# A change to a kernel

A Trainium2 kernel in raw Bass. Each change is traced through the code before it is run; then its result is given, and at the end why.

## The inputs

From the reference program:

~~~python
kernel_name = 'mk_adaln_d2_jaxref_r8_8cc295'
~~~

The reference program's inputs, by name, type and shape:

~~~text
L0_attn_x: float32 [8, 512, 128]
L0_attn_W_qkv_v: float32 [32, 128]
L0_attn_W_qkv_u: float32 [384, 32]
L0_attn_W_o_v: float32 [32, 128]
L0_attn_W_o_u: float32 [128, 32]
L0_ffn_w_gate: float32 [352, 128]
L0_ffn_w_up: float32 [352, 128]
L0_ffn_w_down: float32 [128, 352]
L0_c: float32 [8, 128]
L0_wmod: float32 [128, 768]
L1_attn_Wq: float32 [128, 1024]
L1_attn_Wk: float32 [128, 1024]
L1_attn_Wv: float32 [128, 1024]
L1_attn_Wo: float32 [1024, 128]
L1_attn_Kq: float32 [16, 64, 64]
L1_attn_Kk: float32 [16, 64, 64]
L1_ffn_Wg: float32 [128, 8]
L1_ffn_W11: float32 [8, 128, 256]
L1_ffn_W12: float32 [8, 128, 256]
L1_ffn_W2: float32 [8, 256, 128]
L1_c: float32 [8, 128]
L1_wmod: float32 [128, 768]
~~~

## The kernel

This version passes the check below. Parts that the changes do not touch are left out, as marked.

~~~python
import numpy as np
import concourse.bass as bass
from concourse import mybir
from concourse.alu_op_type import AluOpType as ALU
from contextlib import ExitStack
F32 = mybir.dt.float32
BF16 = mybir.dt.bfloat16
I32 = mybir.dt.int32
U32 = mybir.dt.uint32
ACT = mybir.ActivationFunctionType
AX = mybir.AxisListType
P = 128
B, T, C = 8, 512, 128
NT = T // P
H0, D0, R0 = 16, 8, 32
NG = H0 // 4
UNITS = NG * NT
# ... lines 18 to 20 left out
H1, D1, F1 = 16, 64, 128
VW = D1 + 1
I1, E1 = 256, 8
EPS_LN, EPS_F, EPS_K, EPS_Q = 1e-5, 1e-12, 1e-8, 1e-12
# ... lines 25 to 30 stand in the diff
    g0_ready s1_ps s1_red nm_ready nmT_ps s2_ps exp_done pv_done ot_ready oT_ps y_ready yT_ps yT_ready
    u2_ps u2_ready at_ps
    var_f rstd_f hq_ready hqT_ps hqT_ready gu_ps sg_ready hh_ready hq2_ready hdT_ps hdT_ready dn_ps dn_added
    cols_a var_a rstd_a xn_a hT_ps_a hT_a g1_ready f_ps d_ready e_ready r_ready n_ready feat_ready v_ready
    tq_ps tq_ready tk_ps tk_ready a_ps am_ready o_ps kv_ps yl_ready kvs_ready wt_ps wt_ready wo_ps wo_added
    cols_m var_m rstd_m xn_m hT_ps_m hT_m lg_ps lm_ready le_ready gv_ps sm_ready fu_ready ex_ps ex_read
# ... lines 37 to 88 stand in the diff
        do("out0", l0, l1 is not None)
def ffn_phase(do, m, f, q):
    if m is not None:
        do("norm_m", m)
    if f is not None:
        do("norm_f", f)
    if m is not None:
        do("turn_m", m)
    if f is not None:
        do("quant_x", f)
    if m is not None:
        do("router", m)
# ... lines 101 to 108 left out
        if f is not None and e in (1, 3):
            do("quant_h", f, e // 2)
        if f is not None and e in (2, 4):
# ... lines 112 to 115 left out
        if f is not None and e in (5, 6):
# ... lines 117 to 120 left out
def whole(round_end, do, loop):
# ... lines 122 to 127 left out
        attention_phase(do, b, b + 1)
        ffn_phase(do, b, b + 1, b + 2)
        round_end(b + 3, True)
# ... lines 131 to 141 stand in the diff
        def sb(name, shape, dt=F32):
            return ctx.enter_context(nc.sbuf_tensor(name, shape, dt))
        def dram(name, shape, dt=F32):
            return nc.dram_tensor(name, shape, dt, kind="Internal").ap()
        def sem(name):
            return ctx.enter_context(nc.semaphore(name))
        S = {name: sem(name) for name in WITHIN}
# ... lines 149 to 154 left out
        mod_rows, mod_out, mod_cols, dve_step = sem("mod_rows"), sem("mod_out"), sem("mod_cols"), S["dve_step"]
        bank = [ctx.enter_context(nc.psum_tensor(f"bank{i}", [P, 512], F32)) for i in range(8)]
        ident, identb = sb("ident", [P, P]), sb("identb", [P, P], BF16)
# ... lines 158 to 162 left out
        hTa = sb("hTa", [P, T])
# ... lines 164 to 171 left out
        QS, KS = sb("QS", [P, H0, T], BF16), sb("KS", [P, H0, T], BF16)
        VA = sb("VA", [P, NT, H0, 32])
        NM, NMB, NMT = sb("NM", [P, NT * H0]), sb("NMB", [P, 2 * NT * H0], BF16), sb("NMT", [P, P], BF16)
        OT = sb("OT", [P, T])
        den = sb("den", [P, NT, 4])
        Y = sb("Y", [P, NT, C])
        amax, scale, inv = sb("amax", [P, 44]), sb("scale", [P, 44]), sb("inv", [P, 44])
        wqf, wkf, wv1 = sb("wqf", [P, H1 * D1]), sb("wkf", [P, H1 * D1]), sb("wv1", [P, H1 * D1])
# ... lines 180 to 184 left out
        fsum, frec = sb("fsum", [P, 2, 16]), sb("frec", [P, 2, 16])
        VB = sb("VB", [P, 2, H1, VW])
        KVS = sb("KVS", [P, H1, VW])
        z1 = sb("z1", [P, 4])
# ... lines 189 to 192 left out
        arena = sb("arena", [P, 18432])
        QF = arena[:, 0:4096].rearrange("p (b h f) -> p b h f", b=2, h=H1)
        KF = arena[:, 4096:8192].rearrange("p (b h f) -> p b h f", b=2, h=H1)
# ... lines 196 to 198 left out
        YL = arena[:, 11264:13312].rearrange("p (b h d) -> p b h d", b=2, h=H1)
        YLT = arena[:, 13312:14336].rearrange("p (c t) -> p c t", c=8)
        PT = arena[:, 14336:18432].rearrange("p (b j t) -> p b j t", b=2, j=4)
# ... lines 202 to 256 left out
        turns += [(raw[:, h * D1:(h + 1) * D1], rawT[:, s, h], P, D1)
                  for s, raw in enumerate((raw_q, raw_k)) for h in range(H1)]
        NPLAIN = len(turns)
# ... lines 260 to 267 stand in the diff
                sp.dma_start(dst, src).then_inc(w_in, 16)
            sp.wait_ge(mod_rows, 12)
            sp.dma_start(mod_d, modr[:, :, :]).then_inc(mod_out, 16)
# ... lines 271 to 273 left out
            def mod_row(n, l):
                return mod_d.rearrange("b k c -> b (k c)")[n if isinstance(n, slice) else bass.ds(n, 1),
                                                           6 * C * l:6 * C * (l + 1)].broadcast_to([P, 6 * C])
# ... lines 277 to 281 left out
            def split(n, beside):
# ... lines 283 to 285 left out
                sp.dma_start(QS[MROW:MROW + 2, :, :].rearrange("p h t -> p (h t)"),
                             QS[64:66, :, :].rearrange("p h t -> p (h t)")).then_inc(S["stack_in"], 16)
                wait_run("parts_out", n, 32)
                for s, (stack, copies) in enumerate(((QS, COPIES_Q), (KS, COPIES_K))):
                    for r, part in enumerate(copies):
                        sp.dma_start(stack[D0 * r:D0 * (r + 1), :, :],
                                     parts_d[s, part].rearrange("h d t -> d h t")).then_inc(S["stack_in"], 16)
            def gates0(n):
                sp.wait_ge(rounds_done, n + 1)
                sp.dma_start(rows0[:, :, :].rearrange("p k c -> p (k c)"), mod_row(n, 0)).then_inc(S["rows0_in"], 16)
            def gates1(n):
                sp.wait_ge(rounds_done, n + 2)
                sp.dma_start(rows1[:, :, :].rearrange("p k c -> p (k c)"), mod_row(n, 1)).then_inc(S["rows1_in"], 16)
            def maxima_turn(n):
# ... lines 300 to 302 left out
                for i in range(NT):
                    sp.dma_start(QS[MROW:MROW + 2, :, i * P:(i + 1) * P], nm_d[:, i]).then_inc(S["nm_in"], 16)
# ... lines 305 to 307 left out
            own = dict(load_q=load_q, split=split, gates0=gates0, gates1=gates1, maxima_turn=maxima_turn, finish=finish)
# ... lines 309 to 312 left out
        def _(pool):
            done = [0]
            def step(ins):
                done[0] += 1
                ins.then_inc(pool_step, 1)
                pool.wait_ge(pool_step, done[0])
# ... lines 319 to 323 left out
            step(nc.gpsimd.affine_select(out=ident[:, :], in_=ident[:, :], compare_op=ALU.not_equal, fill=1.0,
# ... lines 325 to 327 left out
            nc.gpsimd.tensor_copy(identb[:, :], ident[:, :]).then_inc(consts, 1)
            pool.wait_ge(consts, 8)
            def wait(name, k):
                pool.wait_ge(S[name], k)
            def wait_run(name, n, k):
                pool.wait_ge(S[name], n * PER[name] + k)
            def power(kind):
                def run(n, *beside):
# ... lines 336 to 351 stand in the diff
            whole(round_end, lambda name, *k: own[name](*k) if name in own else None, pool.Fori(0, B - 1))
        @block.scalar
        def _(act):
            act.wait_ge(w_in, 16 * len(loads))
            nc.scalar.activation(raw_c, raw_c, ACT.Silu).then_inc(silu_c, 1)
            for n, (src, dst, k, m) in enumerate(turns):
                act.wait_ge(set_ps, n + 1)
                nc.scalar.copy(dst, bank[n % 8][0:m, 0:k]).then_inc(set_ev, 1)
            n = len(turns)
            for w in (wqf, wkf):
                for g in range(2):
                    act.wait_ge(set_ps, n + 1)
                    nc.scalar.copy(w[:, g * 512:(g + 1) * 512], bank[n % 8][:, :]).then_inc(set_ev, 1)
                    n += 1
            def wait(name, k):
                act.wait_ge(S[name], k)
            def wait_run(name, n, k):
                act.wait_ge(S[name], n * PER[name] + k)
            def modulated(kind, dst, src, c, s):
                def run(n, *beside):
                    wait(f"cols_{kind}", 1)
                    wait(f"hT_ps_{kind}", 1)
                    nc.scalar.activation(dst, src, ACT.Identity, scale=cols[kind][:, c:c + 1],
                                         bias=cols[kind][:, s:s + 1]).then_inc(S[f"hT_{kind}"], 1)
                return run
            def low_rank(n, beside):
                wait("u_ps", 1)
                nc.scalar.copy(uT, bank[7][0:R0, :]).then_inc(S["u_ready"], 1)
            def qkv(n, beside):
                for s in range(2):
                    wait("qk_ps", s + 1)
                    nc.scalar.copy(parts[:, 3 * s, :], bank[5 + s][:, :]).then_inc(S["hi_ready"], 1)
# ... lines 384 to 399 stand in the diff
                wait("u2_ps", 1)
                nc.scalar.copy(U2, bank[6][0:R0, :]).then_inc(S["u2_ready"], 1)
            def quant_x(n):
                wait("hqT_ps", 1)
                nc.scalar.copy(hqT, bank[7][:, :]).then_inc(S["hqT_ready"], 1)
            def gate_up(n, i):
# ... lines 406 to 409 left out
            def down(n, j, beside):
                wait("hdT_ps", j + 1)
                if j >= 2:
# ... lines 413 to 428 stand in the diff
            def turn_k(n, k):
                wait("tk_ps", k + 1)
                nc.scalar.copy(TK[:, k % 2], bank[1][:, :].rearrange("p (h t) -> p h t", h=4)).then_inc(S["tk_ready"], 1)
            def project(n, i):
                for r in range(2):
                    wait("wt_ps", 2 * i + r + 1)
                    nc.scalar.copy(YLT[:, 4 * r:4 * r + 4, :], bank[1][:, :].rearrange("p (k t) -> p k t", k=4)).then_inc(S["wt_ready"], 1)
            def router(n):
                wait("lm_ready", 1)
                nc.scalar.activation(lg[:, :, :], lg[:, :, :], ACT.Exp).then_inc(S["le_ready"], 1)
            def gate_value(n, u):
                wait("gv_ps", u + 1)
                if u >= 2:
                    wait("fu_ready", u - 1)
                nc.scalar.activation(SGM[:, u % 2, :], bank[2 * (u % 2)][:, :], ACT.Silu).then_inc(S["sm_ready"], 1)
# ... lines 444 to 458 stand in the diff
                return steps[0]
            def step(ins):
                dve.wait_ge(dve_step, mark(ins))
            def wait(name, k):
                dve.wait_ge(S[name], k)
            def wait_run(name, n, k):
                dve.wait_ge(S[name], n * PER[name] + k)
            def quantize(src, dst, n, nb, scratch):
                qv, qc, qt = (t[0:n, 0:nb * BLK].rearrange("p (b k) -> p b k", k=BLK) for t in scratch)
                wide = lambda t: t[0:n, 0:nb].unsqueeze(2).broadcast_to([n, nb, BLK])
# ... lines 469 to 478 left out
            nc.vector.memset(QS[32:64, :, :], 0.0).then_inc(consts, 1)
            nc.vector.memset(QS[64:128, :, :], 0.0).then_inc(consts, 1)
            nc.vector.memset(KS[32:64, :, :], 1.0).then_inc(consts, 1)
            nc.vector.memset(KS[64:128, :, :], 0.0).then_inc(consts, 1)
            nc.vector.memset(VB[:, :, :, :], 1.0).then_inc(consts, 1)
# ... lines 484 to 486 left out
            nc.vector.memset(VA[:, :, :, D0:D0 + 1], 1.0).then_inc(consts, 1)
# ... lines 488 to 494 left out
            for l in range(2):
                dve.wait_ge(set_ps, last + 3 * l + 2)
                for j in range(6):
                    src = bank[2 * l + j // 4][0:B, (j % 4) * C:(j % 4 + 1) * C]
                    dst = modr[:, 6 * l + j, :]
                    if j in (GA, GB):
# ... lines 501 to 504 left out
                        nc.vector.scalar_tensor_tensor(dst, dst, 0.25, sgn, ALU.max, ALU.mult).then_inc(mod_rows, 1)
                        dve.wait_ge(mod_rows, 6 * l + j + 1)
                    else:
                        nc.vector.tensor_scalar(dst, src, 1.0 if j in (CA, CB) else 0.0, None, ALU.add).then_inc(mod_rows, 1)
                dve.wait_ge(set_ps, last + 3 * l + 3)
                pc = bank[4 + l][:, 0:6 * B].rearrange("p (j b) -> p j b", j=6)
                for j in range(6):
                    nc.vector.tensor_scalar(modT[:, 0:B, 6 * l + j], pc[:, j, :], 1.0 if j in (CA, CB) else 0.0, None,
                                            ALU.add).then_inc(mod_cols, 1)
            dve.wait_ge(mod_cols, 12)
            dve.wait_ge(consts, 8)
            def normed(kind, x, dst, n):
                if kind != "f":
                    nc.vector.tensor_copy(cols[kind][:, :], modT[:, bass.ds(n, 1), :].rearrange("p o k -> p (o k)")).then_inc(S[f"cols_{kind}"], 1)
                for i in range(NT):
                    m = mark(nc.vector.bn_stats(stats[kind][:, i, :], x[:, i, :]))
                dve.wait_ge(dve_step, m)
                for i in range(NT):
                    m = mark(nc.vector.bn_aggr(mv[kind][:, i, :], stats[kind][:, i, :]))
                dve.wait_ge(dve_step, m)
                nc.vector.tensor_scalar(var[kind][:, :], mv[kind][:, :, 1], EPS_LN, None, ALU.add).then_inc(S[f"var_{kind}"], 1)
            def scaled(kind, x, dst, n):
                wait(f"rstd_{kind}", 1)
                for i in range(NT):
                    ins = nc.vector.tensor_scalar(dst[:, i, :], x[:, i, :], mv[kind][:, i, 0:1], rstd[kind][:, i:i + 1],
                                                  ALU.subtract, ALU.mult)
                    if kind != "f":
                        ins.then_inc(S[f"xn_{kind}"], 1)
                    else:
                        m = mark(ins)
                if kind == "f":
                    dve.wait_ge(dve_step, m)
            wide = lambda rows, r, n, k: rows[0:n, r, :].unsqueeze(1).broadcast_to([n, k, C])
            def norm_q(n, beside):
                wait_run("x_in", n, 16)
                normed("q", xin, xn[:, 0], n)
            def turn_q0(n, beside):
                scaled("q", xin, xn[:, 0], n)
            def split(n, beside):
# ... lines 544 to 551 left out
                nc.vector.tensor_copy(VA[:, :, :, 0:D0], bank[7][:, :].rearrange("p (i h d) -> p i h d", i=NT, h=H0)).then_inc(S["v0_ready"], 1)
            def gates0(n):
                wait_run("rows0_in", n, 16)
# ... lines 555 to 585 stand in the diff
                wait("at_ps", 1)
                nc.vector.tensor_tensor(xb0[:, :, :], xin[:, :, :], bank[7][:, :].rearrange("p (i c) -> p i c", i=NT),
                                        ALU.add).then_inc(S["x_used"], 1)
            def norm_f(n):
                wait_run("x_used", n, 1)
                normed("f", xb0, xn[:, 1], n)
            def quant_x(n):
                scaled("f", xb0, xn[:, 1], n)
                step(nc.vector.tensor_tensor(h2, xn[:, 1], wide(rows0, CB, P, NT), ALU.mult))
                step(nc.vector.tensor_tensor(h2, h2, wide(rows0, SB_, P, NT), ALU.add))
                quantize(h2.rearrange("p i (b k) -> p (i b) k", k=BLK),
                         hq.rearrange("p i (b k) -> p (i b) k", k=BLK), P, 32, quant_ffn).then_inc(S["hq_ready"], 1)
            def gate_up(n, i):
                wait("sg_ready", i + 1)
                nc.vector.tensor_tensor(hh[:, i % 2, :], sg[:, i % 2, :], bank[6][:, 0:I0], ALU.mult).then_inc(S["hh_ready"], 1)
            def quant_h(n, pair):
# ... lines 602 to 606 left out
            def down(n, j, beside):
                wait("dn_ps", j + 1)
                nc.vector.tensor_tensor(xb0[:, j, :], xb0[:, j, :], bank[7][:, 384:512], ALU.add).then_inc(S["dn_added"], 1)
            def norm_a(n):
                wait("dn_added", NT)
                normed("a", xb0, xn[:, 1], n)
            def turn_a(n):
                scaled("a", xb0, xn[:, 1], n)
# ... lines 615 to 626 stand in the diff
                nc.vector.tensor_tensor(F[:, :, D1:F1], w(fmin), f, ALU.subtract).then_inc(S["d_ready"], 1)
            def f_sum(n, u):
# ... lines 629 to 650 stand in the diff
                                        causal[:, :].unsqueeze(1).broadcast_to([P, 4, P]), ALU.mult).then_inc(S["am_ready"], 1)
            def attend(n, k):
# ... lines 653 to 662 stand in the diff
                if i == 0:
# ... lines 664 to 669 stand in the diff
            def norm_m(n):
                wait("wo_added", NT)
                normed("m", xb1, xn[:, 0], n)
            def turn_m(n):
                scaled("m", xb1, xn[:, 0], n)
            def router(n):
                w8 = lambda t: t.unsqueeze(2).broadcast_to([P, NT, E1])
                wait("lg_ps", 1)
                logits = bank[0][:, 0:NT * E1].rearrange("p (i e) -> p i e", i=NT)
                step(nc.vector.tensor_reduce(lmx[:, :], logits, AX.X, ALU.max))
# ... lines 680 to 686 left out
                dve.wait_ge(dve_step, m)
                for i in range(NT):
                    m = mark(nc.vector.max_index(topi[:, i, :], top[:, i, :], lg[:, i, :]))
                dve.wait_ge(dve_step, m)
# ... lines 691 to 700 left out
            def gate_value(n, u):
# ... lines 702 to 705 left out
                nc.vector.tensor_tensor(FU[:, e % 2, k, :], SGM[:, u % 2, :], bank[2 * (u % 2) + 1][:, :],
                                        ALU.mult).then_inc(S["fu_ready"], 1)
            def expert_out(n, e):
# ... lines 709 to 713 left out
                for i in range(NT):
# ... lines 715 to 717 left out
                    else:
                        ins = nc.vector.scalar_tensor_tensor(acc[:, i, :], o, wgt[:, i, e:e + 1], acc[:, i, :], ALU.mult, ALU.add)
                ins.then_inc(S["ex_read"], 1)
            def finish(n):
                wait("ex_read", E1)
                step(nc.vector.tensor_tensor(acc[:, :, :], acc[:, :, :], wide(rows1, GB, P, NT), ALU.mult))
                nc.vector.tensor_tensor(acc[:, :, :], xb1[:, :, :], acc[:, :, :], ALU.add).then_inc(S["out_ready"], 1)
            def round_end(n, ffn):
                step(nc.vector.memset(lmx[:, :], 0.0))
                dve.wait_ge(S["arrived"], 3)
                dve.sem_clear(cleared)
# ... lines 729 to 738 stand in the diff
        def _(pe):
            def mm(o, l, r, start=True, stop=True):
                return nc.tensor.matmul(o, l, r, start=start, stop=stop)
# ... lines 742 to 744 left out
            for n, (src, dst, k, m) in enumerate(turns):
# ... lines 746 to 749 left out
                nc.tensor.transpose(bank[n % 8][0:m, 0:k], src, ident[0:k, 0:k]).then_inc(set_ps, 1)
# ... lines 751 to 759 left out
            for l in range(2):
                for part, (lo, hi) in enumerate(((0, 512), (512, 768))):
                    mm(bank[2 * l + part][0:B, 0:hi - lo], cT[:, l], raw_mod[:, l, lo:hi]).then_inc(set_ps, 1)
# ... lines 763 to 767 left out
            def wait(name, k):
                pe.wait_ge(S[name], k)
            def wait_run(name, n, k):
                pe.wait_ge(S[name], n * PER[name] + k)
            def turned(kind, n, src, dst):
                for i in range(NT):
                    wait(f"xn_{kind}", i + 1)
                    ins = nc.tensor.transpose(dst[:, i * P:(i + 1) * P], src[:, i, :], ident[:, :])
                ins.then_inc(S[f"hT_ps_{kind}"], 1)
            def turn_q0(n, beside):
# ... lines 778 to 780 left out
            def low_rank(n, beside):
                wait("hT_q", 1)
                mm(bank[7][0:R0, :], wvT[:, :], hTq).then_inc(S["u_ps"], 1)
            def qkv(n, beside):
# ... lines 785 to 788 left out
                for s in range(2):
                    mm(bank[5 + s][:, :], wuT[:, s * C:(s + 1) * C], uT).then_inc(S["qk_ps"], 1)
# ... lines 791 to 804 stand in the diff
            def ring(n, item):
                at = RING.index(item)
                if at >= 2:
# ... lines 808 to 837 stand in the diff
                    ins = nc.tensor.transpose(bank[5][:, i * P:(i + 1) * P], Y[:, i, :], ident[:, :])
                ins.then_inc(S["yT_ps"], 1)
                wait("yT_ready", 1)
                mm(bank[6][0:R0, :], wovT[:, :], YT).then_inc(S["u2_ps"], 1)
                wait("u2_ready", 1)
                wait("g0_ready", 1)
                for i in range(NT):
                    ins = mm(bank[7][:, i * C:(i + 1) * C], U2[:, i * P:(i + 1) * P], wou_g[:, :])
                ins.then_inc(S["at_ps"], 1)
            def quant_x(n):
# ... lines 848 to 851 left out
            def gate_up(n, i):
# ... lines 853 to 857 left out
                mm(bank[6][:, 0:I0], hqT[:, i * P:(i + 1) * P], wupT[:, :]).then_inc(S["gu_ps"], 1)
            def down(n, j, beside):
# ... lines 860 to 864 left out
                for k, (o, w) in enumerate(IC):
                    ins = nc.tensor.transpose(bank[7][0:w, k * P:(k + 1) * P], hq2[:, j % 2, o:o + w], ident[:, :])
                ins.then_inc(S["hdT_ps"], 1)
                wait("hdT_ready", j + 1)
                for k, (o, w) in enumerate(IC):
                    ins = mm(bank[7][:, 384:512], hdT[0:w, j % 2, k, :], wdT_g[0:w, k, :], k == 0, k == 2)
                ins.then_inc(S["dn_ps"], 1)
            def turn_a(n):
# ... lines 873 to 887 stand in the diff
                return ins
            def turn_q(n, k):
                i, g = k // 4, k % 4
                if k >= 1:
# ... lines 892 to 903 stand in the diff
                for j in range(4):
                    ins = mm(bank[2][:, j * P:(j + 1) * P], TK[:, k % 2, j, :], TQ[:, k % 2, j, :])
                ins.then_inc(S["a_ps"], 1)
# ... lines 907 to 913 stand in the diff
                    wait("kvs_ready", k - 3)
                for j in range(4):
                    h = 4 * g + j
                    o = bank[3][:, j * VW:(j + 1) * VW]
                    ins = mm(o, AM[:, k % 2, j, :], VB[:, i % 2, h, :], True, i == 0)
                    if i >= 1:
                        ins = mm(o, TQ[:, k % 2, j, :], KVS[:, h, :], False, True)
# ... lines 921 to 929 left out
            def project(n, i):
                k = 4 * i + 4
                wait("yl_ready", k)
                wait("tk_ready", min(k + 2, STEPS))
# ... lines 934 to 942 left out
                wait("kvs_ready", min(k + 1, STEPS))
# ... lines 944 to 948 left out
            def turn_m(n):
                turned("m", n, xn[:, 0], bank[4])
            def router(n):
# ... lines 952 to 955 left out
            def gate_value(n, u):
# ... lines 957 to 961 left out
                mm(bank[2 * (u % 2)][:, :], w11[:, e, k * P:(k + 1) * P], hTm)
                mm(bank[2 * (u % 2) + 1][:, :], w12[:, e, k * P:(k + 1) * P], hTm).then_inc(S["gv_ps"], 1)
            def expert_out(n, e):
# ... lines 965 to 967 left out
                for i in range(NT):
                    for k in range(2):
# ... lines 970 to 977 stand in the diff
                wait("v0_ready", 1)
                if ffn:
# ... lines 980 to 982 left out
            whole(round_end, lambda name, *k: own[name](*k) if name in own else None, pe.Fori(0, B - 1))
# ... lines 984 to 999 left out
~~~

## The check

Each version is built for the chip and then run in the instruction-level simulator with its race detector on. The run must end, and the outputs must be finite and agree with the reference within bounds. A version can fail by a data race, a semaphore race, a deadlock, NaN or inf, wrong values, a read of memory that it has not written, or a refusal by the build. The simulator fills memory that was never written with NaN and refuses most reads of bytes that still belong to an earlier tile.

## Change 1, to the kernel above

~~~diff
--- before.py
+++ after.py
@@ -25,6 +25,7 @@
 SA, CA, GA, SB_, CB, GB = range(6)
 COPIES_Q, COPIES_K = (0, 0, 1, 1, 0, 2), (0, 1, 0, 1, 2, 0)
 MROW = len(COPIES_Q) * D0
+GAP = 8
 STEPS = NT * 4
 WITHIN = """
     cols_q var_q rstd_q xn_q hT_ps_q hT_q u_ps u_ready qk_ps hi_ready v0_ps v0_ready
@@ -37,52 +38,73 @@
     dve_step arrived""".split()
 PER = dict(x_in=16, split_ready=2, parts_out=32, stack_in=16 * 13, rows0_in=16, rows1_in=16, nmT_ready=1, nm_out=16,
            nm_in=16 * NT, x_used=1, out_ready=1, out_stored=16)
+def layer0_tiles(do, n):
+    for t in range(4 * H0 + 2):
+        if t < 4 * H0:
+            do("s1", n, t)
+        if t >= 2:
+            do("s1_max", n, t - 2)
+        yield
+    do("maxima_turn", n)
+    for _ in range(GAP):
+        yield
+    for k in range(4 * UNITS + 4):
+        m, j = k // 4, k % 4
+        if j == 3 and m % 4 == 0 and m > 0:
+            do("group", n, m // 4 - 1)
+        if m < UNITS:
+            do("s2", n, k)
+        if j == 1 and m > 0:
+            do("pv", n, m - 1)
+        yield
 def attention_phase(do, l1, l0):
     if l0 is not None:
         do("gates0", l0)
+    tiles = layer0_tiles(do, l0) if l0 is not None else iter(())
     if l1 is not None:
         do("gates1", l1)
-    for U in range(6):
-        if l1 is not None:
-            do("features", l1, U)
-        if l0 is not None and U < 4:
-            do("maxima", l0, U)
-    if l1 is not None:
-        do("features_end", l1, 0)
+        do("features", l1, 0)
+        for U in range(5):
+            do("shift", l1, U)
+            next(tiles, None)
+            do("features", l1, U + 1)
+            next(tiles, None)
         do("turn_q", l1, 0)
         do("turn_k", l1, 0)
         do("scores", l1, 0)
-    for n in range(STEPS):
-        i, g = n // 4, n % 4
-        more = l1 is not None and n + 1 < STEPS
-        if l1 is not None and g == 3 and i + 1 < NT:
-            do("features_end", l1, i + 1)
-        if more:
-            do("turn_q", l1, n + 1)
-        if l0 is not None and n < 6:
-            do("maxima", l0, 4 + 2 * n)
-        if l0 is not None and 7 <= n < 15:
-            do("probabilities", l0, 2 * (n - 7))
-        if more:
-            do("turn_k", l1, n + 1)
-        if l1 is not None and g < 3 and i + 1 < NT:
-            do("features", l1, 6 * (i + 1) + 2 * g)
-            do("features", l1, 6 * (i + 1) + 2 * g + 1)
-        if l1 is not None:
+        for n in range(STEPS):
+            more = n + 1 < STEPS
+            U = 3 * ((n + 1) // 2) + 3 if n % 2 else 3 * (n // 2) + 5
+            if more:
+                do("turn_q", l1, n + 1)
+            next(tiles, None)
+            if U < 6 * NT:
+                do("shift", l1, U)
+            elif U == 6 * NT:
+                do("shift_end", l1)
+            next(tiles, None)
+            if more:
+                do("turn_k", l1, n + 1)
+            if U + 1 < 6 * NT:
+                do("features", l1, U + 1)
+            next(tiles, None)
             do("attend", l1, n)
-        if l0 is not None and n < 6:
-            do("maxima", l0, 5 + 2 * n)
-        if l0 is not None and n == 6:
-            do("maxima_turn", l0)
-        if l0 is not None and 7 <= n < 15:
-            do("probabilities", l0, 2 * (n - 7) + 1)
-        if l1 is not None and g == 0 and i > 0:
-            do("project", l1, i - 1)
-        if more:
-            do("scores", l1, n + 1)
-    if l0 is not None:
-        do("probabilities", l0, UNITS)
-        do("probabilities", l0, UNITS + 1)
+            next(tiles, None)
+            do("divide", l1, n)
+            next(tiles, None)
+            do("divided", l1, n)
+            if n % 2 and U + 1 < 6 * NT:
+                do("shift", l1, U + 1)
+                do("features", l1, U + 2)
+            next(tiles, None)
+            if n % 4 == 0 and n > 0:
+                do("project", l1, n // 4 - 1)
+            next(tiles, None)
+            if more:
+                do("scores", l1, n + 1)
+            next(tiles, None)
+    for _ in tiles:
+        pass
     if l1 is not None:
         do("project", l1, NT - 1)
     if l0 is not None:
@@ -131,11 +153,11 @@
     attention_phase(do, B - 1, None)
     ffn_phase(do, B - 1, None, None)
 RING = []
-for _m in range(UNITS + 2):
-    if _m < UNITS:
-        RING += [("s", 4 * _m + j) for j in range(4)]
-    if _m % 4 == 1 and _m > 1:
-        RING.append(("t", (_m - 5) // 4))
+for _k in range(4 * UNITS + 4):
+    if _k % 16 == 3 and _k > 3:
+        RING.append(("t", _k // 16 - 1))
+    if _k < 4 * UNITS:
+        RING.append(("s", _k))
 def build(nc, a, out):
     ctx = ExitStack()
     with ctx:
@@ -260,8 +282,9 @@
         turns += [(g[:, q * C:(q + 1) * C], w[:, q * WR:(q + 1) * WR], WR, P)
                   for g, w in ((gq, wgT), (uq, wupT)) for q in range(4)]
         turns += [(dq[:, o:o + n], wdT[0:n, k, :], P, n) for k, (o, n) in enumerate(IC)]
-        def feature_rows(i, part):
-            return (QF, KF)[part // 2][:, i % 2, 8 * (part % 2):8 * (part % 2) + 8, :]
+        def feature_rows(u):
+            h = u // 2
+            return (QF, KF)[u % 2][:, (h // 2) % 2, 8 * (h % 2):8 * (h % 2) + 8, :]
         @block.sync
         def _(sp):
             for dst, src in loads:
@@ -336,16 +359,16 @@
                     wait(f"var_{kind}", 1)
                     nc.gpsimd.tensor_tensor(rstd[kind][:, :], var[kind][:, :], expo[:, :], ALU.pow).then_inc(S[f"rstd_{kind}"], 1)
                 return run
-            def features(n, U):
-                i, part = U // 6, U % 6
-                if not 1 <= part <= 4:
+            def shift(n, U):
+                h, kind = U // 3, U % 3
+                if kind == 0:
                     return
-                u = 4 * i + part - 1
+                u = 2 * h + kind - 1
                 wait("r_ready", u + 1)
-                v = feature_rows(i, part - 1).rearrange("p h (s f) -> p (h s) f", s=2)
+                v = feature_rows(u).rearrange("p h (s f) -> p (h s) f", s=2)
                 nc.gpsimd.tensor_tensor(v, v, frec[:, u % 2, :].unsqueeze(2).broadcast_to([P, 16, D1]),
                                         ALU.mult).then_inc(S["n_ready"], 1)
-            own = dict(features=features, norm_q=power("q"), norm_f=power("f"), norm_a=power("a"), norm_m=power("m"))
+            own = dict(shift=shift, norm_q=power("q"), norm_f=power("f"), norm_a=power("a"), norm_m=power("m"))
             def round_end(n, ffn):
                 pool.drain().then_inc(S["arrived"], 1)
                 pool.wait_ge(rounds_done, n)
@@ -384,16 +407,13 @@
             def maxima_turn(n):
                 wait("nmT_ps", 1)
                 nc.scalar.copy(NMT[:, :], bank[5][:, 0:64].bitcast(BF16)).then_inc(S["nmT_ready"], 1)
-            def probabilities(n, m):
-                if m >= UNITS:
-                    return
-                if m >= 2:
+            def s2(n, k):
+                m, j = k // 4, k % 4
+                if m >= 2 and j == 0:
                     wait("pv_done", m - 1)
-                for j in range(4):
-                    k = 4 * m + j
-                    wait("s2_ps", k + 1)
-                    nc.scalar.activation(PT[:, m % 2, j, :], bank[5 + RING.index(("s", k)) % 2][:, :],
-                                         ACT.Exp, scale=float(D0) ** -0.5).then_inc(S["exp_done"], 1)
+                wait("s2_ps", k + 1)
+                nc.scalar.activation(PT[:, m % 2, j, :], bank[5 + RING.index(("s", k)) % 2][:, :],
+                                     ACT.Exp, scale=float(D0) ** -0.5).then_inc(S["exp_done"], 1)
             def out0(n, beside):
                 wait("yT_ps", 1)
                 nc.scalar.copy(YT, bank[5][:, :]).then_inc(S["yT_ready"], 1)
@@ -413,16 +433,16 @@
                     wait("dn_ps", j - 1)
                 nc.scalar.copy(hdT[:, j % 2, 0:2, :], bank[7][:, 0:256].rearrange("p (k t) -> p k t", k=2))
                 nc.scalar.copy(hdT[0:96, j % 2, 2, :], bank[7][0:96, 256:384]).then_inc(S["hdT_ready"], 1)
-            def features(n, U):
-                i, part = U // 6, U % 6
-                if part < 4:
-                    F = feature_rows(i, part)
-                    wait("d_ready", 4 * i + part + 1)
+            def shift(n, U):
+                h, kind = U // 3, U % 3
+                if kind < 2:
+                    F = feature_rows(2 * h + kind)
+                    wait("d_ready", 2 * h + kind + 1)
                     nc.scalar.activation(F, F, ACT.Exp).then_inc(S["e_ready"], 1)
                 else:
-                    h = 8 * (part - 4)
                     wait("f_ps", U + 1)
-                    nc.scalar.copy(VB[:, i % 2, h:h + 8, 0:D1], bank[0][:, :].rearrange("p (h d) -> p h d", h=8)).then_inc(S["v_ready"], 1)
+                    nc.scalar.copy(VB[:, (h // 2) % 2, 8 * (h % 2):8 * (h % 2) + 8, 0:D1],
+                                   bank[0][:, :].rearrange("p (h d) -> p h d", h=8)).then_inc(S["v_ready"], 1)
             def turn_q(n, k):
                 wait("tq_ps", k + 1)
                 nc.scalar.copy(TQ[:, k % 2], bank[1][:, :].rearrange("p (h t) -> p h t", h=4)).then_inc(S["tq_ready"], 1)
@@ -444,15 +464,15 @@
             own = dict(
                 turn_q0=modulated("q", hTq, bank[7][:, :], CA, SA), turn_a=modulated("a", hTa[:, :], bank[7][:, :], 6 + CA, 6 + SA),
                 turn_m=modulated("m", hTm, bank[4][:, :], 6 + CB, 6 + SB_), low_rank=low_rank, qkv=qkv,
-                maxima_turn=maxima_turn, probabilities=probabilities, out0=out0, quant_x=quant_x, gate_up=gate_up, down=down,
-                features=features, turn_q=turn_q, turn_k=turn_k, project=project, router=router, gate_value=gate_value)
+                maxima_turn=maxima_turn, s2=s2, out0=out0, quant_x=quant_x, gate_up=gate_up, down=down,
+                shift=shift, turn_q=turn_q, turn_k=turn_k, project=project, router=router, gate_value=gate_value)
             def round_end(n, ffn):
                 act.drain().then_inc(S["arrived"], 1)
                 act.wait_ge(rounds_done, n)
             whole(round_end, lambda name, *k: own[name](*k) if name in own else None, act.Fori(0, B - 1))
         @block.vector
         def _(dve):
-            steps = [0]
+            steps, z_done = [0], [0]
             def mark(ins):
                 steps[0] += 1
                 ins.then_inc(dve_step, 1)
@@ -555,31 +575,28 @@
                 nc.vector.tensor_tensor(wou_g[:, :], wouT[:, :], rows0[0:R0, GA, :], ALU.mult)
                 nc.vector.tensor_tensor(wdT_g[:, 0:2, :], wdT[:, 0:2, :], wide(rows0, GB, P, 2), ALU.mult)
                 nc.vector.tensor_tensor(wdT_g[0:96, 2, :], wdT[0:96, 2, :], rows0[0:96, GB, :], ALU.mult).then_inc(S["g0_ready"], 1)
-            def maxima(n, h):
+            def s1_max(n, u):
+                h, i = u // 4, u % 4
                 nm = NM[:, :].rearrange("p (i h) -> p i h", i=NT)
-                for i in range(NT):
-                    u = 4 * h + i
-                    wait("s1_ps", u + 1)
-                    nc.vector.tensor_reduce(nm[:, i, h:h + 1], bank[5 + u % 3][:, :], AX.X, ALU.max,
-                                            negate=True).then_inc(S["s1_red"], 1)
+                wait("s1_ps", u + 1)
+                nc.vector.tensor_reduce(nm[:, i, h:h + 1], bank[5 + u % 3][:, :], AX.X, ALU.max,
+                                        negate=True).then_inc(S["s1_red"], 1)
             def maxima_turn(n):
                 wait("s1_red", 4 * H0)
                 step(nc.vector.tensor_copy(NMB[:, 0:64], NM[:, :]))
                 nc.vector.tensor_tensor(NMB[:, 64:128], NM[:, :], NMB[:, 0:64], ALU.subtract).then_inc(S["nm_ready"], 1)
-            def probabilities(n, m):
-                if m % 4 == 0 and m > 0:
-                    g = m // 4 - 1
-                    wait("pv_done", m)
+            def pv(n, m):
+                if m % 4 == 3:
+                    wait("pv_done", m + 1)
                     nc.vector.tensor_copy(OT[:, :], bank[7][:, :]).then_inc(S["ot_ready"], 1)
-                if m % 4 == 1 and m > 1:
-                    g = (m - 5) // 4
-                    wait("oT_ps", g + 1)
-                    o = bank[5 + RING.index(("t", g)) % 2][:, :].rearrange("p (i j d) -> p i j d", i=NT, j=4)
-                    step(nc.vector.reciprocal(den[:, :, :], o[:, :, :, D0]))
-                    for i in range(NT):
-                        y = Y[:, i, 32 * g:32 * g + 32].rearrange("p (j d) -> p j d", j=4)
-                        ins = nc.vector.tensor_tensor(y, o[:, i, :, 0:D0], den[:, i, :].unsqueeze(2).broadcast_to([P, 4, D0]), ALU.mult)
-                    ins.then_inc(S["y_ready"], 1)
+            def group(n, g):
+                wait("oT_ps", g + 1)
+                o = bank[5 + RING.index(("t", g)) % 2][:, :].rearrange("p (i j d) -> p i j d", i=NT, j=4)
+                step(nc.vector.reciprocal(den[:, :, :], o[:, :, :, D0]))
+                for i in range(NT):
+                    y = Y[:, i, 32 * g:32 * g + 32].rearrange("p (j d) -> p j d", j=4)
+                    ins = nc.vector.tensor_tensor(y, o[:, i, :, 0:D0], den[:, i, :].unsqueeze(2).broadcast_to([P, 4, D0]), ALU.mult)
+                ins.then_inc(S["y_ready"], 1)
             def out0(n, beside):
                 if beside:
                     wait("wo_added", NT)
@@ -615,12 +632,12 @@
             def gates1(n):
                 wait_run("rows1_in", n, 16)
                 nc.vector.tensor_tensor(wo1_g[:, :, :], wo1[:, :, :], wide(rows1, GA, P, 8), ALU.mult).then_inc(S["g1_ready"], 1)
-            def f_shift(n, i, part):
-                u = 4 * i + part
+            def f_shift(n, U):
+                u = 2 * (U // 3) + U % 3
                 f = bank[0][:, :].rearrange("p (h d) -> p h d", h=8)
-                F = feature_rows(i, part)
+                F = feature_rows(u)
                 w = lambda t: t[:, u % 2, :].unsqueeze(2).broadcast_to([P, 8, D1])
-                wait("f_ps", 6 * i + part + 1)
+                wait("f_ps", U + 1)
                 nc.vector.tensor_reduce(fmax[:, u % 2, :], f, AX.X, ALU.max)
                 step(nc.vector.tensor_reduce(fmin[:, u % 2, :], f, AX.X, ALU.min))
                 nc.vector.tensor_tensor(F[:, :, 0:D1], f, w(fmax), ALU.subtract)
@@ -629,22 +646,22 @@
                 wait("e_ready", u + 1)
                 if u >= 2:
                     wait("n_ready", u - 1)
-                step(nc.vector.tensor_reduce(fsum[:, u % 2, :], feature_rows(u // 4, u % 4).rearrange("p h (s f) -> p (h s) f", s=2), AX.X, ALU.add))
+                step(nc.vector.tensor_reduce(fsum[:, u % 2, :], feature_rows(u).rearrange("p h (s f) -> p (h s) f", s=2), AX.X, ALU.add))
                 nc.vector.reciprocal(frec[:, u % 2, :], fsum[:, u % 2, :]).then_inc(S["r_ready"], 1)
             def f_floor(n, u):
-                F = feature_rows(u // 4, u % 4)
+                F = feature_rows(u)
                 wait("n_ready", u + 1)
                 nc.vector.tensor_scalar(F, F, EPS_F, None, ALU.max).then_inc(S["feat_ready"], 1)
-            def features(n, U):
-                i, part = U // 6, U % 6
-                if part < 4:
-                    f_shift(n, i, part)
-                if 1 <= part <= 4:
-                    f_sum(n, 4 * i + part - 1)
-                if 2 <= part <= 4:
-                    f_floor(n, 4 * i + part - 2)
-            def features_end(n, i):
-                f_floor(n, 4 * i + 3)
+            def shift(n, U):
+                h, kind = U // 3, U % 3
+                if kind < 2:
+                    f_shift(n, U)
+                if kind > 0:
+                    f_sum(n, 2 * h + kind - 1)
+                if kind != 1 and U > 0:
+                    f_floor(n, 2 * h - 1 + kind // 2)
+            def shift_end(n):
+                f_floor(n, 4 * NT - 1)
             def scores(n, k):
                 wait("a_ps", k + 1)
                 nc.vector.tensor_tensor(AM[:, k % 2], bank[2][:, :].rearrange("p (h t) -> p h t", h=4),
@@ -653,10 +670,7 @@
                 i, g = k // 4, k % 4
                 wait("o_ps", k + 1)
                 o = bank[3][:, 0:4 * VW].rearrange("p (h d) -> p h d", h=4)
-                step(nc.vector.tensor_scalar(z1[:, :], o[:, :, D1], EPS_F, None, ALU.add))
-                step(nc.vector.reciprocal(z1[:, :], z1[:, :]))
-                nc.vector.tensor_tensor(YL[:, i % 2, 4 * g:4 * g + 4, :], o[:, :, 0:D1],
-                                        z1[:, :].unsqueeze(2).broadcast_to([P, 4, D1]), ALU.mult).then_inc(S["yl_ready"], 1)
+                z_done[0] = mark(nc.vector.tensor_scalar(z1[:, :], o[:, :, D1], EPS_F, None, ALU.add))
                 wait("kv_ps", k + 1)
                 kv = bank[4][:, 0:4 * VW].rearrange("p (h d) -> p h d", h=4)
                 s = KVS[:, 4 * g:4 * g + 4, :]
@@ -664,6 +678,15 @@
                     nc.vector.tensor_copy(s, kv).then_inc(S["kvs_ready"], 1)
                 else:
                     nc.vector.tensor_tensor(s, kv, s, ALU.add).then_inc(S["kvs_ready"], 1)
+            def divide(n, k):
+                dve.wait_ge(dve_step, z_done[0])
+                z_done[0] = mark(nc.vector.reciprocal(z1[:, :], z1[:, :]))
+            def divided(n, k):
+                i, g = k // 4, k % 4
+                o = bank[3][:, 0:4 * VW].rearrange("p (h d) -> p h d", h=4)
+                dve.wait_ge(dve_step, z_done[0])
+                nc.vector.tensor_tensor(YL[:, i % 2, 4 * g:4 * g + 4, :], o[:, :, 0:D1],
+                                        z1[:, :].unsqueeze(2).broadcast_to([P, 4, D1]), ALU.mult).then_inc(S["yl_ready"], 1)
             def project(n, i):
                 wait("wo_ps", i + 1)
                 nc.vector.tensor_tensor(xb1[:, i, :], xb0[:, i, :], bank[4][:, 0:C], ALU.add).then_inc(S["wo_added"], 1)
@@ -729,10 +752,10 @@
                 steps[0] = 0
                 nc.vector.memset(lmx[:, :], 0.0).then_inc(rounds_done, 1)
             own = dict(
-                norm_q=norm_q, turn_q0=turn_q0, split=split, gates0=gates0, maxima=maxima, maxima_turn=maxima_turn,
-                probabilities=probabilities, out0=out0, norm_f=norm_f, quant_x=quant_x, gate_up=gate_up, quant_h=quant_h,
-                down=down, norm_a=norm_a, turn_a=turn_a, gates1=gates1, features=features, features_end=features_end,
-                scores=scores, attend=attend, project=project, norm_m=norm_m, turn_m=turn_m, router=router,
+                norm_q=norm_q, turn_q0=turn_q0, split=split, gates0=gates0, s1_max=s1_max, maxima_turn=maxima_turn,
+                pv=pv, group=group, out0=out0, norm_f=norm_f, quant_x=quant_x, gate_up=gate_up, quant_h=quant_h,
+                down=down, norm_a=norm_a, turn_a=turn_a, gates1=gates1, shift=shift, shift_end=shift_end,
+                scores=scores, attend=attend, divide=divide, divided=divided, project=project, norm_m=norm_m, turn_m=turn_m, router=router,
                 gate_value=gate_value, expert_out=expert_out, finish=finish)
             whole(round_end, lambda name, *k: own[name](*k) if name in own else None, dve.Fori(0, B - 1))
         @block.tensor
@@ -791,14 +814,13 @@
                 for i in range(NT):
                     ins = mm(bank[7][:, i * C:(i + 1) * C], uT[:, i * P:(i + 1) * P], wuT[:, 2 * C:3 * C])
                 ins.then_inc(S["v0_ps"], 1)
-            def maxima(n, h):
-                if h == 0:
+            def s1(n, u):
+                if u == 0:
                     wait_run("stack_in", n, PER["stack_in"])
-                for i in range(NT):
-                    u = 4 * h + i
-                    if u >= 3:
-                        wait("s1_red", u - 2)
-                    mm(bank[5 + u % 3][:, :], QS[:, h, i * P:(i + 1) * P], KS[:, h, :]).then_inc(S["s1_ps"], 1)
+                if u >= 3:
+                    wait("s1_red", u - 2)
+                h, i = u // 4, u % 4
+                mm(bank[5 + u % 3][:, :], QS[:, h, i * P:(i + 1) * P], KS[:, h, :]).then_inc(S["s1_ps"], 1)
             def maxima_turn(n):
                 wait("nm_ready", 1)
                 nc.tensor.transpose(bank[5][:, 0:64].bitcast(BF16), NMB[:, :], identb[:, :]).then_inc(S["nmT_ps"], 1)
@@ -808,30 +830,27 @@
                     kind, k = RING[at - 2]
                     wait("exp_done" if kind == "s" else "y_ready", k + 1)
                 return bank[5 + at % 2]
-            def probabilities(n, m):
-                if m == 0:
+            def s2(n, k):
+                if k == 0:
                     wait_run("nm_in", n, PER["nm_in"])
-                if m < UNITS:
-                    g, c = m // 4, m % 4
-                    for j in range(4):
-                        dst = ring(n, ("s", 4 * m + j))
-                        mm(dst[:, :], KS[:, 4 * g + j, c * P:(c + 1) * P], QS[:, 4 * g + j, :]).then_inc(S["s2_ps"], 1)
-                if 1 <= m <= UNITS:
-                    g, c = (m - 1) // 4, (m - 1) % 4
-                    if c == 0 and g >= 1:
-                        wait("ot_ready", g)
-                    wait("exp_done", 4 * m)
-                    for j in range(4):
-                        ins = mm(bank[7][32 * j:32 * j + 32, :], VA[:, c, 4 * g + j, :], PT[:, (m - 1) % 2, j, :],
-                                 start=c == 0, stop=c == NT - 1)
-                    ins.then_inc(S["pv_done"], 1)
-                if m % 4 == 1 and m > 1:
-                    g = (m - 5) // 4
-                    wait("ot_ready", g + 1)
-                    dst = ring(n, ("t", g))
-                    for i in range(NT):
-                        ins = nc.tensor.transpose(dst[:, i * P:(i + 1) * P], OT[:, i * P:(i + 1) * P], ident[:, :])
-                    ins.then_inc(S["oT_ps"], 1)
+                g, c, j = k // 16, k // 4 % 4, k % 4
+                dst = ring(n, ("s", k))
+                mm(dst[:, :], KS[:, 4 * g + j, c * P:(c + 1) * P], QS[:, 4 * g + j, :]).then_inc(S["s2_ps"], 1)
+            def pv(n, m):
+                g, c = m // 4, m % 4
+                if c == 0 and g >= 1:
+                    wait("ot_ready", g)
+                wait("exp_done", 4 * m + 4)
+                for j in range(4):
+                    ins = mm(bank[7][32 * j:32 * j + 32, :], VA[:, c, 4 * g + j, :], PT[:, m % 2, j, :],
+                             start=c == 0, stop=c == NT - 1)
+                ins.then_inc(S["pv_done"], 1)
+            def group(n, g):
+                wait("ot_ready", g + 1)
+                dst = ring(n, ("t", g))
+                for i in range(NT):
+                    ins = nc.tensor.transpose(dst[:, i * P:(i + 1) * P], OT[:, i * P:(i + 1) * P], ident[:, :])
+                ins.then_inc(S["oT_ps"], 1)
             def out0(n, beside):
                 wait("y_ready", NG)
                 for i in range(NT):
@@ -873,15 +892,15 @@
                 wait("v0_ready", 1)
                 turned("a", n, xn[:, 1], bank[7])
             def features(n, U):
-                i, part = U // 6, U % 6
-                w = (wqf, wkf, wv1)[part // 2]
+                h, kind = U // 3, U % 3
+                w = (wqf, wkf, wv1)[kind]
                 if U >= 1:
-                    i_, part_ = (U - 1) // 6, (U - 1) % 6
-                    if part_ < 4:
-                        wait("d_ready", 4 * i_ + part_ + 1)
+                    if kind == 0:
+                        wait("v_ready", h)
                     else:
-                        wait("v_ready", 2 * i_ + part_ - 3)
-                mm(bank[0][:, :], hTa[:, i * P:(i + 1) * P], w[:, 512 * (part % 2):512 * (part % 2 + 1)]).then_inc(S["f_ps"], 1)
+                        wait("d_ready", 2 * h + kind)
+                mm(bank[0][:, :], hTa[:, (h // 2) * P:(h // 2 + 1) * P],
+                   w[:, 512 * (h % 2):512 * (h % 2 + 1)]).then_inc(S["f_ps"], 1)
             def four_turned(F, i, g):
                 for j in range(4):
                     ins = nc.tensor.transpose(bank[1][:, j * P:(j + 1) * P], F[:, i % 2, 4 * g + j, :], ident[:, :])
@@ -892,12 +911,12 @@
                     wait("tk_ready", k)
                 if k >= 6 and g == 2:
                     wait("wt_ready", 2 * ((k - 6) // 4 + 1))
-                wait("feat_ready", 4 * i + 1 + g // 2)
+                wait("feat_ready", 2 * (k // 2) + 1)
                 four_turned(QF, i, g).then_inc(S["tq_ps"], 1)
             def turn_k(n, k):
                 i, g = k // 4, k % 4
                 wait("tq_ready", k + 1)
-                wait("feat_ready", 4 * i + 3 + g // 2)
+                wait("feat_ready", 2 * (k // 2) + 2)
                 four_turned(KF, i, g).then_inc(S["tk_ps"], 1)
             def scores(n, k):
                 wait("tk_ready", k + 1)
@@ -907,7 +926,7 @@
             def attend(n, k):
                 i, g = k // 4, k % 4
                 wait("am_ready", k + 1)
-                wait("v_ready", 2 * i + 1 + g // 2)
+                wait("v_ready", k // 2 + 1)
                 if k >= 1:
                     wait("yl_ready", k)
                 if i >= 1:
@@ -970,8 +989,8 @@
                         ins = mm(bank[4][:, i * C:(i + 1) * C], FU[:, e % 2, k, i * P:(i + 1) * P], w2[:, e, k, :], k == 0, k == 1)
                 ins.then_inc(S["ex_ps"], 1)
             own = dict(
-                turn_q0=turn_q0, low_rank=low_rank, qkv=qkv, maxima=maxima, maxima_turn=maxima_turn,
-                probabilities=probabilities, out0=out0, quant_x=quant_x, gate_up=gate_up, down=down, turn_a=turn_a,
+                turn_q0=turn_q0, low_rank=low_rank, qkv=qkv, s1=s1, maxima_turn=maxima_turn,
+                s2=s2, pv=pv, group=group, out0=out0, quant_x=quant_x, gate_up=gate_up, down=down, turn_a=turn_a,
                 features=features, turn_q=turn_q, turn_k=turn_k, scores=scores, attend=attend,
                 project=project, turn_m=turn_m, router=router, gate_value=gate_value, expert_out=expert_out)
             def round_end(n, ffn):
~~~

### Trace

1. Hunks in order.
- New `GAP`. `layer0_tiles` and `attention_phase` interleave layer 0 tile by tile with layer 1 steps.
- `RING` is rebuilt with "t" entries in new places (banks 5/6).
- `feature_rows(u)` uses half-block h=u//2, kind u%2.
- Pool `features` becomes `shift` (r_ready, n_ready, frec).
- ACT gets `s2` (PT, exp_done) and `shift` (QF/KF exp, VB copy, bank 0).
- DVE gets `s1_max`, `pv`, `group`, `shift`, `shift_end`. `attend` is split into `attend`/`divide`/`divided` (z1, bank 3, KVS, YL), with `z_done`.
- PE gets `s1`, `s2`, `pv`, `group`, new waits in `features`, new feat_ready counts in `turn_q`, `turn_k`, and the v_ready count in `attend` rewritten with the same value.
- The `own` tables are renamed.

2. Names. Pool has `shift`; ACT has `shift, s2`; DVE has `s1_max, pv, group, shift, shift_end, divide, divided`; PE has `s1, s2, pv, group, features`. Every new `do` name has its workers, and the SP keeps `maxima_turn`. With l0 None, `iter(())` works with `next(tiles, None)`. With l1 None, `for _ in tiles` runs everything.

3. Are all feature units visited once? Prologue: features 0, then shift 0..4 and features 1..5. Loop: n=0 U=5 (shift 5, features 6); n=1 U=6 (shift 6, features 7, shift 7, features 8); n=2 U=8; n=3 U=9 and 10; n=11 U=21: shift 21, features 22, shift 22, features 23; n=12 U=23: shift 23, no features; n=13 U=24: `shift_end`; n=14, 15 give 26, 27, nothing. The 24 units are each done once, in order.

4. Bank 0. `features(U)` waits for its predecessor's reader. Kind 0 waits v_ready h (the v of h-1 is the h-th copy). Kind 1 waits d_ready 2h+1, kind 2 waits 2h+2. U=1 gives d_ready 1; U=3 gives v_ready 1; U=23 (h=7) gives d_ready 16. All match the sole reader of the previous bank contents.

5. Feature chain. DVE shift(1): f_shift u=1, f_sum 0 (e_ready 1, from ACT shift 0). Pool shift(1) normalises u=0. DVE shift(2): f_sum 1 (e_ready 2), f_floor 0 (n_ready 1). Shift(3): f_floor(2*1-1=1), n_ready 2 from Pool shift(2). Shift(5): f_floor 2. Shift(6): f_floor 3. Shift(23): f_floor 14; `shift_end`: f_floor 15. The sequence is 0..15, so counts identify units. frec reuse is held by `wait("n_ready", u - 1)`.

6. Consumers. `turn_q(k)` waits feat_ready 2*(k//2)+1. For k=2 that is 3, met by shift 5 at n=0 before turn_q(2) at n=1. `turn_k(2)` needs 4, met by shift 6 placed before it at n=1. k=14: turn_q needs 15 (shift 23, n=12); turn_k needs 16 (`shift_end` precedes turn_k(14) at n=13). k=0: 1 and 2, from shifts 2 and 3. `attend(k)` waits v_ready k//2+1: k=2 needs 2 (shift 5), k=14 needs 8 (shift 23). No wait points forward.

7. Are QF/KF/VB overwritten too soon? Slot 0, heads 0-7, is rewritten by shift 12 at n=5. Its readers are turn_q/k(0,1) and attend(0,1). DVE has waited f_ps 13, issued on PE after attend(4), and matmuls complete in program order (PSUM page of the Trainium skill). U=14 writes VB at n=6, behind f_ps 15. U=15 at n=7 rewrites heads 8-15, last used by attend(3). U=18 at n=9 rewrites slot 1's first half, last used by attend(5). Closed by the f_ps wait.

8. Layer 0 maxima. s1(3) waits s1_red 1, and s1_max(0) comes at t=2; s1(63) waits 61, s1_max(60) at t=62. At t=64 and 65 the last two reductions run. `maxima_turn` waits s1_red 64, so banks 5, 6, 7 are drained. s2(0) waits nm_in, behind ACT's bank 5 copy. Bank 7's earlier v0 content is guarded by `wait("v0_ready", 1)` in turn_a or round_end.

9. Ring against tiles. `group` comes at k=19, 35, 51, 67 before s2(k), and RING inserts "t" before ("s",k) at k%16==3, k>3: same places. ("t",0) is index 19, bank 6, waits exp_done 18. ("s",20), index 21, waits y_ready 1 from group(0) at k=19. ("s",63) is index 66, bank 5; ("t",3) is 67, bank 6, waiting on ("s",62). Correct through the tail; out0 waits y_ready 4.

10. PT and OT. ACT s2(8) waits pv_done 1; pv(0) was issued at k=5. pv(3) at k=17 makes DVE copy OT; group(0) at 19 waits ot_ready 1; pv(4) at k=21 waits ot_ready 1 before overwriting bank 7. The next OT copy waits pv_done 8, behind group(0)'s transposes on PE. pv(15) at k=65 waits exp_done 64, before group(3).

11. Split division. `z_done` holds the mark of the z1 write. `divide` waits on it, the reciprocal is marked, and `divided` waits on that mark; a semaphore is one of the cures that the Vector page of the Trainium skill names for a same-engine read after write. Can an intervening `step` satisfy these early? Later marks are larger and come from the same FIFO engine, so no. `steps[0] = 0` at round end is after the last divided. The next z1 write waits o_ps k+2, behind PE's `wait("yl_ready", k)`. That wait also keeps bank 3 from being overwritten until YL is read.

12. KVS now precedes YL. The KVS write waits kv_ps, after PE's o matmuls read the old KVS. The PE bank 4 guard lies partly in lines left out, but yl_ready k now also follows kvs_ready k on DVE, so the printed wait is stronger than before. `project` waits yl_ready 4, tk_ready 6, kvs_ready 5 at n=4: divided(3), turn_k(5), attend(4) all precede. The final project waits 16 each, all present.

13. TQ/TK/AM and bank 1. turn_q(k+1) on ACT waits a tq_ps issued after attend(k-1), the last reader of that slot. Project(0) at n=4 precedes turn_q(6) at n=5 with its wt_ready 2 wait. AM[k%2] is rewritten after a_ps k+1, issued behind attend(k-2).

14. Deadlock. All engines walk one common order, and every traced wait is met by an item earlier in it, or by the same item's workers in chain (DVE shift to Pool shift uses the previous unit). Yields, 66+8+68=142 against 138 `next` calls, leave a remainder that `for _ in tiles` drains before out0.

15. Weighing. No fault was found. The riskiest new access is the delayed bank 3 and z1 read in `divided`, closed by `dve.wait_ge(dve_step, z_done[0])` and PE's yl_ready wait. The residual risk is in left-out lines. The forecast is a pass.

Verdict before the run: it passes the check (chance of passing: 88 in 100).

### Result

The version passed the check.

## Why change 1 passed

A near version failed with a data race:

~~~text
RaceCondition: Single-core race (core 0)
READ(arena) without proper synchronization with prior op WRITE(arena) which is DVE instruction #560, but this READ is only synchronized with DVE instructions through #559.
Prior Instruction I-2252 : DVE TensorScalarPtr wait:S[n_ready]>=16 out=[dt.float32@arena_set+7168:[[18432, 128], [1, 1024]]] in=[dt.float32@arena_set+7168:[[18432, 128], [1, 1024]], 0.000000000001] op0=AluOpType.max reverse0=False op1=AluOpType.bypass reverse1=False apply_transpose=False is_tensor_scalar_addr=False is_scalar_tensor_tensor=False is_tensor_tensor_scan=False negate_second_output=False  update:S[feat_ready]++1
[cut]
~~~

From that version to this one:

~~~diff
--- before.py
+++ after.py
@@ -81,5 +81,5 @@
             if U < 6 * NT:
                 do("shift", l1, U)
-            elif n % 2:
+            elif U == 6 * NT:
                 do("shift_end", l1)
             next(tiles, None)
~~~

The weak place is the last feature floor. `shift_end` runs `f_floor(n, 4 * NT - 1)`, unit 15, and must run once. The formula for `U` gives 23, 24, 26 and 27 for n = 12 to 15, so `elif U == 6 * NT:` is true only at n = 13. `turn_k` of steps 14 and 15 then waits for feat_ready 16.

The near version had `elif n % 2:`, also true at n = 15. The floor ran again and raised feat_ready to 17, a count no printed wait requires. The message fits this: it waits n_ready>=16, writes `arena_set+7168` in place (4096 + 2048 + 1024, KF slot 1, heads 8 to 15) and updates feat_ready.

The reader is not named. Likely it is a PE read of KF for `kv_ps` in `attend(15)`, in lines left out. That item waits for am_ready 16, raised by DVE `scores(15)`. The two tile calls in between run k = 55 and 56, with no DVE work, so `scores(15)` fits as #559 and the second floor as #560. The message decides the case: a read must be ordered after the prior write of the same bytes. The placement of the calls comes from the code.

On a chip. No chip run of this version is shown, and a pass in the simulator leaves that open.

The trace in hindsight. The forecast was right. Step 3 decided it: it placed `shift_end` at n = 13 and nothing at n = 14 and 15, and step 6 put it before `turn_k(14)`.

Step 7 is false in "f_ps 13, issued on PE after attend(4)". `features(12)` runs at n = 4 after `turn_k(5)` and before `attend(4)`, so it follows `attend(3)`. The readers `attend(0)` and `attend(1)` are still covered. Step 11 is loose in "until YL is read": `yl_ready` is raised by the instruction that reads bank 3 and writes YL, so the wait holds bank 3 until YL is written.

Steps 7 and 12 rest partly on left-out lines: the PE reads in `attend` and the bank 4 guard. The pass settles those for the checker on this program, as it does the residual doubt in step 15.

To carry over. When software-pipelined stages are reordered with index arithmetic, list every trip on which the tail call fires, including trips past the last unit; an extra in-place write can satisfy its own wait while no later reader waits for its increment.
